# A change to a kernel

A Trainium2 kernel in raw Bass. Each change is traced through the code before it is run; then its result is given, and at the end why.

## The inputs

From the reference program:

~~~python
kernel_name = 'mk_dlrm_tower_d1_rec_r8_cf98f0'
~~~

The reference program's inputs, by name, type and shape:

~~~text
dense_ctx: float32 [1024, 16]
ids: int32 [1024, 39]
tbl_0: float32 [1250, 32]
tbl_1: float32 [12500, 32]
tbl_2: float32 [1000, 32]
tbl_3: float32 [1250, 32]
tbl_4: float32 [1000, 32]
tbl_5: float32 [1000, 32]
tbl_6: float32 [125000, 32]
tbl_7: float32 [1000, 32]
tbl_8: float32 [1250, 32]
tbl_9: float32 [1000, 32]
tbl_10: float32 [1000, 32]
tbl_11: float32 [1000, 32]
tbl_12: float32 [1250, 32]
tbl_13: float32 [12500, 32]
tbl_14: float32 [1250, 32]
tbl_15: float32 [125000, 32]
tbl_16: float32 [1250, 32]
tbl_17: float32 [12500, 32]
tbl_18: float32 [1250, 32]
tbl_19: float32 [1250, 32]
tbl_20: float32 [125000, 32]
tbl_21: float32 [12500, 32]
tbl_22: float32 [1000, 32]
tbl_23: float32 [125000, 32]
tbl_24: float32 [125000, 32]
tbl_25: float32 [1000, 32]
tbl_26: float32 [1000, 32]
tbl_27: float32 [1000, 32]
tbl_28: float32 [1000, 32]
tbl_29: float32 [1000, 32]
tbl_30: float32 [1000, 32]
tbl_31: float32 [1250, 32]
tbl_32: float32 [1000, 32]
tbl_33: float32 [125000, 32]
tbl_34: float32 [125000, 32]
tbl_35: float32 [12500, 32]
tbl_36: float32 [1000, 32]
tbl_37: float32 [12500, 32]
tbl_38: float32 [1000, 32]
W_top1: float32 [208, 512]
b_top1: float32 [512]
W_top2: float32 [512, 256]
b_top2: float32 [256]
W_top3: float32 [256, 1]
L0_rec_W1: float32 [1521, 128]
L0_rec_W2: float32 [2496, 128]
~~~

## The kernel

This version passes the check below. Parts that the changes do not touch are left out, as marked.

~~~python
from contextlib import ExitStack
import concourse.bass as bass
import numpy as np
from concourse import mybir
B = 1024
NF = 39
D = 32
K1 = 128
HALF = K1 // 2
K2 = 128
DC = 16
T1, T2 = 512, 256
P = 128
TILES = B // P
PAIRS = 4
GT = 512
GB = GT // D
QUAD = P // D
PARTS = 3
KX = PARTS * NF
HM = (NF + 1) // 2
GI = 2 * HM
GR = HALF + HM * 2
NPROD = 6
NARR = 4
LEFT = 64
CH = 8
CHUNKS = D // CH
ALU = mybir.AluOpType
ACT = mybir.ActivationFunctionType
BF16 = mybir.dt.bfloat16
F32 = mybir.dt.float32
I32 = mybir.dt.int32
ARRAYS_OF = [(0, 1), (0, 2), (1, 2), (0, 3), (1, 3), (2, 3)]
BASE_SETS = [(0, 1, 3, 10), (0, 4, 15, 20), (0, 6, 14, 27)]
LEFT_STEP = 17
def plan_products():
    fields = [[] for _ in range(NARR)]
    for base in BASE_SETS:
        for turn in range(NF):
            for a in range(NARR):
                fields[a].append((base[a] + turn) % NF)
    step = 0
    used = set()
    while len(fields[0]) < P:
        i, j = step, (step + LEFT_STEP) % NF
        if i not in used and j not in used:
            used |= {i, j}
# ... lines 49 to 62 left out
def loop_tiles(pair):
    return [t for t in range(NPROD) if any(p and p[0] == p[1] for p in pair[t])]
# ... lines 65 to 111 left out
def columns_of(part):
    at, out = 0, {}
    for name, a in part.items():
        out[name] = (at, at + a.shape[1])
        at += a.shape[1]
    return out, at
class Tile:
    def __init__(self, eng, reg, mul, add, slot, known, first=False, last=False):
        self.eng, self.reg, self.mul, self.add, self.known = eng, reg, mul, add, known
        self.slot, self.first, self.last = slot, first, last
        self.turn = None if last else PAIRS - 1 if first else PAIRS - 2
    def linear(self, by, plus):
        if self.reg is None:
            return by * self.add + plus
        key = (by * self.mul, by * self.add + plus)
        if key not in self.known:
            self.known[key] = self.eng.snap(self.reg * key[0] + key[1])
        return self.known[key]
    def pairs(self, q):
        return self.linear(PAIRS, q)
    def starts(self, q, back=1):
        return self.first and q < back
    def tiles(self, n):
        return self.linear(1, n)
def over_tiles(eng, body):
    body(Tile(eng, None, 0, 0, 0, {}, first=True))
    with eng.Fori(0, (TILES - 2) // 2) as it:
        known = {}
        body(Tile(eng, it, 2, 1, 1, known))
        body(Tile(eng, it, 2, 2, 0, known))
    body(Tile(eng, None, 0, TILES - 1, 1, {}, last=True))
def build(nc, ap, out):
# ... lines 144 to 146 left out
    with ExitStack() as ctx:
        def sb(name, shape, dt=F32):
            return ctx.enter_context(nc.sbuf_tensor(name, shape, dt))
        def bank(name):
            return ctx.enter_context(nc.psum_tensor(name, [P, 512], F32))
        def sem(name):
            return ctx.enter_context(nc.semaphore(name))
# ... lines 154 to 170 left out
        x_rest = sb("x_rest", [P, NF, D])
        x_parts = sb("x_parts", [P, D, KX], BF16)
        xt = sb("xt", [KX, 2, P * D], BF16)
# ... lines 174 to 186 left out
        y = sb("y", [1, 2, P])
        ring = [bank(f"ring{i}") for i in range(3)]
        acc = [bank("acc_a"), bank("acc_b")]
        misc = bank("misc")
        gram = ctx.enter_context(nc.psum_tensor("gram", [P, 2, 512], F32))
        def cf(name):
            return const[:, cols[name][0]:cols[name][1]]
        def cb(name):
            return constb[0:KX, cols[name][0]:cols[name][1]]
        s_ids = sem("s_ids")
        s_const = sem("s_const")
        s_wpair = sem("s_wpair")
        s_wlayer2 = sem("s_wlayer2")
        s_wtop = sem("s_wtop")
        s_dense = [sem("s_dense0"), sem("s_dense1")]
        gathered = [sem("gathered0"), sem("gathered1")]
        constb_ready = sem("constb_ready")
        zeroed = sem("zeroed")
        w_step = sem("w_step")
        off_done = sem("off_done")
        w_ready = sem("w_ready")
        ids_copied = sem("ids_copied")
        gather_go = sem("gather_go")
        hi_ready = sem("hi_ready")
        x_split = sem("x_split")
        mid_ready = sem("mid_ready")
        lo_ready = sem("lo_ready")
        xtr_done = sem("xtr_done")
        xt_ready = sem("xt_ready")
        z_done = sem("z_done")
        z2_ready = sem("z2_ready")
# ... lines 218 to 224 left out
        y_out = sem("y_out")
        sel_done = [sem(f"sel_done{j}") for j in range(2 * NARR + 1)]
        array_ready = [sem(f"array_ready{j}") for j in range(2 * NARR)]
        squares_ready = sem("squares_ready")
        prod_ready = [[sem(f"prod_ready{g}{k}") for k in range(NPROD)] for g in range(2)]
        main_done = sem("main_done")
        hidden_ready = [sem("hidden_ready_a"), sem("hidden_ready_b")]
        htt_done = sem("htt_done")
        hx_hidden = sem("hx_hidden")
        xsel_done = sem("xsel_done")
        hx_fields = sem("hx_fields")
        apart_ready = sem("apart_ready")
        gram_done = [sem("gram_done_a"), sem("gram_done_b")]
        m_ready = [sem("m_ready_a"), sem("m_ready_b")]
        g_ready = [sem("g_ready_a"), sem("g_ready_b")]
        block = ctx.enter_context(nc.Block())
        @block.sync
        def _(sp):
            sp.dma_start(ids[:, :, :], ap["ids"].rearrange("(t p) f -> p t f", p=P)).then_inc(s_ids, 16)
            sp.dma_start(const[:, :], ap["const"]).then_inc(s_const, 16)
            sp.dma_start(w_first[:, :, :], ap["w_first"]).then_inc(s_wpair, 16)
            sp.dma_start(w_second[:, :, :], ap["w_second"]).then_inc(s_wpair, 16)
            sp.dma_start(w_layer2[:, :, :], ap["w_layer2"]).then_inc(s_wlayer2, 16)
            sp.dma_start(w_final1[:, :, :], ap["w_final1"]).then_inc(s_wlayer2, 16)
            sp.dma_start(w_top1_z1[0:HALF, :], ap["W_top1"][0:HALF, :]).then_inc(s_wtop, 16)
            sp.dma_start(w_top1_z2[:, :], ap["W_top1"][HALF:HALF + K2, :]).then_inc(s_wtop, 16)
            sp.dma_start(w_top1_z1[HALF:, :], ap["W_top1"][HALF + K2:, :]).then_inc(s_wtop, 16)
            sp.dma_start(w_top2[:, :, :], ap["W_top2"].rearrange("(k p) n -> p k n", p=P)).then_inc(s_wtop, 16)
            sp.dma_start(w_top3[:, :], ap["W_top3"]).then_inc(s_wtop, 16)
            sp.dma_start(b_top1[:, :], ap["b_top1"]).then_inc(s_wtop, 16)
            sp.dma_start(b_top2[:, :], ap["b_top2"]).then_inc(s_wtop, 16)
            def store_y(n):
                sp.wait_ge(y_ready, n.tiles(0))
                slot = 1 - n.slot
                sp.dma_start(out[:, bass.ds(n.linear(P, -P), P)], y[0:1, slot, :]).then_inc(y_out, 16)
            def tile(n):
                if not n.first:
                    store_y(n)
                    sp.wait_ge(y_out, n.linear(16, 0))
                sp.dma_start(z1_dense[HALF:, n.slot, :], ap["dense_t"][:, bass.ds(n.linear(P, 0), P)])\
                  .then_inc(s_dense[n.slot], 16)
            over_tiles(sp, tile)
            store_y(Tile(sp, None, 0, TILES, 0, {}))
            sp.wait_ge(y_out, 16 * TILES)
        @block.gpsimd
        def _(pool):
            pool.wait_ge(s_ids, 16)
            def tile(n):
                if not n.first:
                    pool.wait_ge(x_split, n.tiles(0))
                pool.tensor_copy(ids_now[:, n.slot, :], ids[:, bass.ds(n.tiles(0), 1), :].rearrange("p a f -> p (a f)"))\
                    .then_inc(ids_copied, 1)
                pool.wait_ge(ids_copied, n.tiles(1))
                pool.sem_inc(gather_go, 1)
                for f in range(NF):
                    pool.indirect_dma_start(
                        out=x[:, n.slot, f, :], out_offset=None, in_=ap[f"tbl_{f}"],
                        in_offset=bass.IndirectOffsetOnAxis(ap=ids_now[:, n.slot, f:f + 1], axis=0),
                    ).then_inc(gathered[n.slot], 16)
            over_tiles(pool, tile)
        @block.tensor
        def _(pe):
            def transposes(n, t, c):
                pe.wait_ge(lo_ready, n.tiles(t + 1))
                bf = misc[:, :].bitcast(BF16)
                for i in range(CH):
                    last = nc.tensor.transpose(bf[0:KX, i * P:(i + 1) * P], x_parts[:, c * CH + i, :],
                                               constb[:, cols["ident"][0]:cols["ident"][1]])
                last.then_inc(xtr_done, 1)
            def select(n, q, j):
                slot = (n.slot + q // PAIRS) % 2
                pe.wait_ge(xt_ready, n.pairs(PAIRS * (q // PAIRS) + CHUNKS))
                before = (*array_ready, squares_ready)[j - 3 if j >= 3 else j + 6]
                if j >= 3:
                    pe.wait_ge(before, n.pairs(q + 1))
                elif not n.starts(q):
                    pe.wait_ge(before, n.pairs(q))
                base = (q % PAIRS) * 2 * GT
                if j < 2 * NARR:
                    g, a = divmod(j, NARR)
                    last = nc.tensor.matmul(ring[j % 3][:, :], cb("sel")[:, a * P:(a + 1) * P],
                                            xt[:, slot, base + g * GT:base + (g + 1) * GT], start=True, stop=True)
                else:
                    for g in range(2):
                        last = nc.tensor.matmul(ring[j % 3][g * LEFT:(g + 1) * LEFT, :], cb("sel_left"),
                                                xt[:, slot, base + g * GT:base + (g + 1) * GT], start=True, stop=True)
                last.then_inc(sel_done[j], 1)
            def hidden(n, q, k):
                if k == 0 and not n.starts(q):
                    for g in range(2):
                        pe.wait_ge(hidden_ready[g], n.pairs(q))
                if k == NPROD - 1:
                    pe.wait_ge(squares_ready, n.pairs(q + 1))
                for g in range(2):
                    rows = slice(0, P)
                    if k < NPROD:
                        pe.wait_ge(prod_ready[g][k], n.pairs(q + 1))
                        right = prod[:, q % 2, g, k, :]
                    else:
                        rows = slice(g * LEFT, (g + 1) * LEFT)
                        right = squares[rows, q % 2, :]
                    last = nc.tensor.matmul(acc[g][g * HALF:(g + 1) * HALF, :], w_pair[rows, k, :], right,
                                            start=(k == 0), stop=(k == NPROD))
                if k == NPROD:
                    last.then_inc(main_done, 1)
            def turn_hidden(n, q):
                for g in range(2):
                    pe.wait_ge(hidden_ready[g], n.pairs(q + 1))
                for u in range(QUAD):
                    last = nc.tensor.transpose(misc[:, u * P:(u + 1) * P], hidden_t[:, u * P:(u + 1) * P], cf("ident"))
                last.then_inc(htt_done, 1)
            def turn_fields(n, q):
                for u in range(2 * QUAD):
                    at = q * 2 * GT + (u % 2) * GT + (u // 2) * P
                    last = nc.tensor.matmul(misc[:, u * GI:(u + 1) * GI], xt[:, n.slot, at:at + P], cb("sel_x"),
                                            start=True, stop=True)
                last.then_inc(xsel_done, 1)
            def gram_sums(n, q, g):
                pe.wait_ge(hx_hidden, n.pairs(q + 1))
                pe.wait_ge(hx_fields, n.pairs(q + 1))
                pe.wait_ge(apart_ready, n.pairs(q + 1))
                if g == 1 or not n.starts(q):
                    pe.wait_ge(m_ready[1 - g], n.pairs(q + g))
                    pe.wait_ge(g_ready[1 - g], n.pairs(q + g))
                for u in range(QUAD):
                    last = nc.tensor.matmul(gram[0:GR, u // 2, (u % 2) * QUAD * GI:(u % 2 + 1) * QUAD * GI],
                                            hx[:, q % 2, 2 * u + g, :], x_apart[:, q % 2, 2 * u + g, :],
                                            start=True, stop=True)
                last.then_inc(gram_done[g], 1)
            def layer2(n):
                pe.wait_ge(m_ready[1], n.pairs(0))
                pe.wait_ge(g_ready[1], n.pairs(0))
                for m in range(HM):
                    nc.tensor.matmul(misc[:, 0:P], w_layer2[:, m, :], m_sum[:, m, :],
                                     start=(m == 0), stop=(m == HM - 1))
                for m in range(HM):
                    c = m % 2
                    last = nc.tensor.matmul(misc[c * HALF:(c + 1) * HALF, P:2 * P], w_final1[0:HALF + GI, m, :],
                                            g_sum[:, m, :], start=(m < 2), stop=(m >= HM - 2))
                last.then_inc(z_done, 1)
            def tower1(n):
                slot = 1 - n.slot
                pe.wait_ge(z1_ready, n.tiles(0))
                pe.wait_ge(s_dense[slot], dense_loads(n))
                for c in range(T1 // P):
                    nc.tensor.matmul(misc[:, c * P:(c + 1) * P], w_top1_z2[:, c * P:(c + 1) * P], z2[:, :],
                                     start=True, stop=False)
                    last = nc.tensor.matmul(misc[:, c * P:(c + 1) * P], w_top1_z1[:, c * P:(c + 1) * P],
                                            z1_dense[:, slot, :], start=False, stop=True)
                last.then_inc(h1_done, 1)
            def tower2(n):
                pe.wait_ge(h1_ready, n.tiles(0))
                for c in range(T2 // P):
                    for k in range(T1 // P):
                        last = nc.tensor.matmul(misc[:, c * P:(c + 1) * P], w_top2[:, k, c * P:(c + 1) * P], h1[:, k, :],
                                                start=(k == 0), stop=(k == T1 // P - 1))
                last.then_inc(h2_done, 1)
            def tower3(n):
                pe.wait_ge(h2_ready, n.tiles(0))
                for k in range(T2 // P):
                    last = nc.tensor.matmul(misc[0:1, 0:P], w_top3[:, k:k + 1], h2[:, k, :],
                                            start=(k == 0), stop=(k == T2 // P - 1))
                last.then_inc(y_done, 1)
            def dense_loads(n):
                if n.reg is None:
                    return 16 * ((n.add - 1) // 2 + 1)
                return n.eng.snap(n.reg * 16 + 16 * ((n.add - 1) // 2 + 1))
            pe.wait_ge(w_step, 1)
            for c in range(len(fixed)):
                last = nc.tensor.matmul(misc[:, c * HALF:(c + 1) * HALF],
                                        cf("off")[0:LEFT, c * P:(c + 1) * P], w_pair[0:LEFT, NPROD, :],
                                        start=True, stop=True)
            last.then_inc(off_done, 1)
            pe.wait_ge(constb_ready, 1)
            first = Tile(pe, None, 0, 0, 0, {}, first=True)
            for c in range(CHUNKS):
                if c == 0:
                    pe.wait_ge(w_ready, 1)
                else:
                    pe.wait_ge(xt_ready, c)
                transposes(first, 0, c)
            for j in range(2 * NARR + 1):
                select(first, 0, j)
            pe.wait_ge(s_wlayer2, 32)
            pe.wait_ge(s_wtop, 7 * 16)
            def pair(n, q):
                more = not (n.last and q == PAIRS - 1)
                late = n.first and q == PAIRS - 1
                turn = q == n.turn
                tower = not n.first
                def ahead(*js):
                    if more and not late:
                        for j in js:
                            select(n, q + 1, j)
                if not n.starts(q, back=2):
                    gram_sums(n, q - 2, 1)
                ahead(0, 1, 2)
                if not n.starts(q):
                    turn_hidden(n, q - 1)
                hidden(n, q, 0)
                ahead(3, 4)
                hidden(n, q, 1)
                if turn:
                    pe.wait_ge(hx_hidden, n.pairs(q))
                    transposes(n, 1, 0)
                elif tower and q == 3:
                    pe.wait_ge(hx_hidden, n.pairs(q))
                    tower2(n)
                hidden(n, q, 2)
                ahead(5, 6, 7)
                if tower and q == 1:
                    pe.wait_ge(hx_hidden, n.pairs(q))
                    layer2(n)
                if turn:
                    pe.wait_ge(xt_ready, n.pairs(CHUNKS + 1))
                    transposes(n, 1, 1)
                hidden(n, q, 3)
                if not n.starts(q):
                    gram_sums(n, q - 1, 0)
                if tower and q == 1:
                    pe.wait_ge(z2_ready, n.tiles(0))
                elif turn:
                    pe.wait_ge(xt_ready, n.pairs(CHUNKS + 2))
                elif tower and q == 3:
                    pe.wait_ge(h2_ready, n.tiles(0))
                elif n.starts(q):
                    pe.wait_ge(xt_ready, CHUNKS)
                else:
                    pe.wait_ge(hx_hidden, n.pairs(q))
                turn_fields(n, q)
                hidden(n, q, 4)
                if tower and q == 1:
                    pe.wait_ge(hx_fields, n.pairs(q + 1))
                    tower1(n)
                if turn:
                    pe.wait_ge(hx_fields, n.pairs(q + 1))
                    transposes(n, 1, 2)
                if tower and q == 3:
                    pe.wait_ge(hx_fields, n.pairs(q + 1))
                    tower3(n)
                ahead(8)
                hidden(n, q, 5)
                if turn:
                    pe.wait_ge(xt_ready, n.pairs(CHUNKS + 3))
                    transposes(n, 1, 3)
                hidden(n, q, 6)
                if late:
                    for j in range(2 * NARR + 1):
                        select(n, q + 1, j)
            def tile(n):
                for q in range(PAIRS):
                    pair(n, q)
            over_tiles(pe, tile)
            end = Tile(pe, None, 0, TILES, 0, {})
            turn_hidden(end, -1)
            gram_sums(end, -2, 1)
            gram_sums(end, -1, 0)
            gram_sums(end, -1, 1)
            layer2(end)
            pe.wait_ge(z2_ready, end.tiles(0))
            tower1(end)
            tower2(end)
            tower3(end)
        @block.scalar
        def _(act):
            copy = ACT.Copy
            act.wait_ge(s_const, 16)
            nc.scalar.activation(constb[:, :], const[:, 0:sel_cols], copy).then_inc(constb_ready, 1)
            def parts_of(slot, k):
                return x_parts[:, :, k * NF:(k + 1) * NF].rearrange("p d f -> p f d")
            def split_hi(n, t):
                slot = (n.slot + t) % 2
                act.wait_ge(gathered[slot], gather_count(n, t))
                if not n.starts(t):
                    act.wait_ge(xtr_done, n.pairs(PAIRS * t))
                nc.scalar.activation(parts_of(slot, 0), x[:, slot, :, :], copy).then_inc(hi_ready, 1)
            def gather_count(n, t):
                if n.reg is None:
                    return 16 * NF * ((n.add + t) // 2 + 1)
                return n.eng.snap(n.reg * (16 * NF) + 16 * NF * ((n.add + t) // 2 + 1))
            def split_mid(n, t):
                act.wait_ge(x_split, n.tiles(t + 2))
                nc.scalar.activation(parts_of(0, 1), x_rest[:, :, :], copy).then_inc(mid_ready, 1)
            def keep_transposes(n, t, c):
                slot = (n.slot + t) % 2
                act.wait_ge(xtr_done, n.pairs(PAIRS * t + c + 1))
                bf = misc[:, :].bitcast(BF16)[0:KX, :].rearrange("p (d b) -> p b d", d=CH)
                to = xt[:, slot, :].rearrange("p (b d) -> p b d", d=D)[:, :, c * CH:(c + 1) * CH]
                nc.scalar.activation(to, bf, copy).then_inc(xt_ready, 1)
            def keep_array(n, q, j):
                act.wait_ge(sel_done[j], n.pairs(q + 1))
                if j < 2 * NARR:
                    g, a = divmod(j, NARR)
                    if not n.starts(q):
                        act.wait_ge(prod_ready[g][NPROD - 1], n.pairs(q))
                    nc.scalar.activation(arrays[:, g, a, :], ring[j % 3][:, :], copy).then_inc(array_ready[j], 1)
                else:
                    if not n.starts(q, back=2):
                        act.wait_ge(main_done, n.pairs(q - 1))
                    nc.scalar.activation(squares[:, q % 2, :], ring[j % 3][:, :], ACT.Square)\
                        .then_inc(squares_ready, 1)
            def keep_hidden(n, q):
                act.wait_ge(main_done, n.pairs(q + 1))
                for g in range(2):
                    rows = slice(g * HALF, (g + 1) * HALF)
                    nc.scalar.activation(hidden_t[rows, :], acc[g][rows, :], copy).then_inc(hidden_ready[g], 1)
            def keep_turned_hidden(n, q):
                act.wait_ge(htt_done, n.pairs(q + 1))
                nc.scalar.activation(hx[:, q % 2, :, 0:HALF], misc[:, :].rearrange("p (u j) -> p u j", j=HALF), copy)\
                    .then_inc(hx_hidden, 1)
            def keep_fields(n, q):
                act.wait_ge(xsel_done, n.pairs(q + 1))
                nc.scalar.activation(hx[:, q % 2, :, HALF:GR],
                                     misc[:, 0:2 * QUAD * GI].rearrange("p (u i) -> p u i", i=GI), copy)\
                    .then_inc(hx_fields, 1)
            def keep_m(n, q, g):
                act.wait_ge(gram_done[g], n.pairs(q + 1))
                src = gram[0:HALF, :, 0:2 * QUAD * GI].rearrange("p h (b i) -> p h b i", i=GI)
                at = (q % PAIRS) * 2 * GB + g * GB
                for par in range(2):
                    to = m_sum[par * HALF:(par + 1) * HALF, :, at:at + GB].rearrange("p m (h b) -> p h b m", h=2)
                    last = nc.scalar.activation(to, src[:, :, :, par * HM:(par + 1) * HM], copy)
                last.then_inc(m_ready[g], 1)
            def keep_z(n):
                act.wait_ge(z_done, n.tiles(0))
                nc.scalar.activation(z1_odd[:, :], misc[HALF:P, P:2 * P], copy)
                nc.scalar.activation(z1_dense[0:HALF, 1 - n.slot, :], misc[0:HALF, P:2 * P], copy)
                nc.scalar.activation(z2[:, :], misc[:, 0:P], copy).then_inc(z2_ready, 1)
            def relu1(n):
                act.wait_ge(h1_done, n.tiles(0))
                for c in range(T1 // P):
                    last = nc.scalar.activation(h1[:, c, :], misc[:, c * P:(c + 1) * P], ACT.Relu,
                                                bias=b_top1[:, c:c + 1])
                last.then_inc(h1_ready, 1)
            def relu2(n):
                act.wait_ge(h2_done, n.tiles(0))
                for c in range(T2 // P):
                    last = nc.scalar.activation(h2[:, c, :], misc[:, c * P:(c + 1) * P], ACT.Relu,
                                                bias=b_top2[:, c:c + 1])
                last.then_inc(h2_ready, 1)
            def keep_y(n):
                act.wait_ge(y_done, n.tiles(0))
                nc.scalar.activation(y[0:1, 1 - n.slot, :], misc[0:1, 0:P], copy).then_inc(y_ready, 1)
            first = Tile(act, None, 0, 0, 0, {}, first=True)
            split_hi(first, 0)
            split_mid(first, 0)
            for c in range(CHUNKS):
                keep_transposes(first, 0, c)
            for j in range(2 * NARR + 1):
                keep_array(first, 0, j)
            act.wait_ge(s_wtop, 7 * 16)
            def pair(n, q):
                more = not (n.last and q == PAIRS - 1)
                late = n.first and q == PAIRS - 1
                turn = q == n.turn
                tower = not n.first
                start = n.turn is not None and q == n.turn - 1
                def ahead(*js):
                    if more and not late:
                        for j in js:
                            keep_array(n, q + 1, j)
                if not n.starts(q):
                    keep_hidden(n, q - 1)
                ahead(0, 1, 2)
                if not n.starts(q):
                    keep_turned_hidden(n, q - 1)
                ahead(3, 4)
                if not n.starts(q, back=2):
                    keep_m(n, q - 2, 1)
                if turn:
                    keep_transposes(n, 1, 0)
                elif tower and q == 3:
                    relu2(n)
                ahead(5)
                if start and not n.first:
                    split_hi(n, 1)
                if turn:
                    keep_transposes(n, 1, 1)
                ahead(6, 7)
                if tower and q == 1:
                    keep_z(n)
                keep_fields(n, q)
                if not n.starts(q):
                    keep_m(n, q - 1, 0)
                if tower and q == 1:
                    relu1(n)
                if turn:
                    keep_transposes(n, 1, 2)
                if tower and q == 3:
                    keep_y(n)
                ahead(8)
                if turn:
                    keep_transposes(n, 1, 3)
                if start and n.first:
                    split_hi(n, 1)
                if start:
                    split_mid(n, 1)
                if late:
                    for j in range(2 * NARR + 1):
                        keep_array(n, q + 1, j)
            def tile(n):
                for q in range(PAIRS):
                    pair(n, q)
            over_tiles(act, tile)
            end = Tile(act, None, 0, TILES, 0, {})
            keep_hidden(end, -1)
            keep_turned_hidden(end, -1)
            keep_m(end, -2, 1)
            keep_m(end, -1, 0)
            keep_m(end, -1, 1)
            keep_z(end)
            relu1(end)
            relu2(end)
            keep_y(end)
        @block.vector
        def _(dve):
            nc.vector.memset(g_sum[:, :, :], 0.0).then_inc(zeroed, 1)
            nc.vector.memset(y[:, :, :], 0.0).then_inc(x_split, 1)
            dve.wait_ge(s_const, 16)
            dve.wait_ge(s_wpair, 32)
            steps = 0
            for k in range(NPROD, -1, -1):
                nc.vector.tensor_scalar(w_second[:, k, :], w_second[:, k, :], cf("second")[:, k:k + 1], None, ALU.mult)\
                  .then_inc(zeroed, 1)
                steps += 1
                dve.wait_ge(zeroed, steps + 1)
                nc.vector.scalar_tensor_tensor(out=w_pair[:, k, :], in0=w_first[:, k, :], scalar=cf("first")[:, k:k + 1],
                                               in1=w_second[:, k, :], op0=ALU.mult, op1=ALU.add).then_inc(w_step, 1)
            dve.wait_ge(off_done, 1)
            dve.wait_ge(w_step, NPROD + 1)
            for c, k in enumerate(fixed):
                last = nc.vector.tensor_tensor(w_pair[:, k, :], w_pair[:, k, :], misc[:, c * HALF:(c + 1) * HALF], ALU.add)
            last.then_inc(w_ready, 1)
            def parts_of(k):
                return x_parts[:, :, k * NF:(k + 1) * NF].rearrange("p d f -> p f d")
            def split_rest(n, t):
                slot = (n.slot + t) % 2
                dve.wait_ge(hi_ready, n.tiles(t + 1))
                nc.vector.tensor_tensor(x_rest[:, :, :], x[:, slot, :, :], parts_of(0), ALU.subtract)\
                  .then_inc(x_split, 1)
            def split_lo(n, t):
                dve.wait_ge(mid_ready, n.tiles(t + 1))
                nc.vector.tensor_tensor(parts_of(2), x_rest[:, :, :], parts_of(1), ALU.subtract).then_inc(lo_ready, 1)
            def multiply(n, q, g, *ks):
                for k in ks:
                    a, b = ARRAYS_OF[k]
                    dve.wait_ge(array_ready[g * NARR + a], n.pairs(q + 1))
                    dve.wait_ge(array_ready[g * NARR + b], n.pairs(q + 1))
                    if not n.starts(q, back=2):
                        dve.wait_ge(main_done, n.pairs(q - 1))
                    nc.vector.tensor_tensor(prod[:, q % 2, g, k, :], arrays[:, g, a, :], arrays[:, g, b, :], ALU.mult)\
                      .then_inc(prod_ready[g][k], 1)
            def set_apart(n, q):
                dve.wait_ge(hx_fields, n.pairs(q + 1))
                src = hx[:, q % 2, :, HALF:GR]
                mask = cf("mask").rearrange("p (b i) -> p b i", i=GI)
                for b in range(QUAD):
                    last = nc.vector.tensor_tensor(
                        x_apart[:, q % 2, :, b * GI:(b + 1) * GI], src,
                        mask[:, b:b + 1, :].to_broadcast([P, 2 * QUAD, GI]), ALU.mult)
                last.then_inc(apart_ready, 1)
            def keep_g(n, q, g):
                dve.wait_ge(gram_done[g], n.pairs(q + 1))
                src = gram[HALF:GR, :, 0:2 * QUAD * GI].rearrange("p h (b i) -> p h b i", i=GI)
                at = (q % PAIRS) * 2 * GB + g * GB
                for par in range(2):
                    to = g_sum[par * HALF:par * HALF + GI, :, at:at + GB].rearrange("p m (h b) -> p h b m", h=2)
                    last = nc.vector.tensor_copy(to, src[:, :, :, par * HM:(par + 1) * HM])
                last.then_inc(g_ready[g], 1)
            def add_z1(n):
                dve.wait_ge(z2_ready, n.tiles(0))
                z1 = z1_dense[0:HALF, 1 - n.slot, :]
                nc.vector.tensor_tensor(z1, z1, z1_odd[:, :], ALU.add)\
                  .then_inc(z1_ready, 1)
            first = Tile(dve, None, 0, 0, 0, {}, first=True)
            split_rest(first, 0)
            split_lo(first, 0)
            for g in range(2):
                multiply(first, 0, g, *range(NPROD))
            def pair(n, q):
                more = not (n.last and q == PAIRS - 1)
                late = n.first and q == PAIRS - 1
                turn = q == n.turn
                tower = not n.first
                start = n.turn is not None and q == n.turn - 1
                def ahead(g, *ks):
                    if more and not late:
                        multiply(n, q + 1, g, *ks)
                ahead(0, 0)
                if not n.starts(q, back=2):
                    keep_g(n, q - 2, 1)
                ahead(0, 1, 2)
                if turn:
                    split_lo(n, 1)
                if start and not n.first:
                    split_rest(n, 1)
                ahead(0, 3, 4, 5)
                ahead(1, *range(NPROD))
                if tower and q == 1:
                    add_z1(n)
                if not n.starts(q):
                    keep_g(n, q - 1, 0)
                set_apart(n, q)
                if start and n.first:
                    split_rest(n, 1)
                if late:
                    for g in range(2):
                        multiply(n, q + 1, g, *range(NPROD))
            def tile(n):
                for q in range(PAIRS):
                    pair(n, q)
            over_tiles(dve, tile)
            end = Tile(dve, None, 0, TILES, 0, {})
            keep_g(end, -2, 1)
            keep_g(end, -1, 0)
            keep_g(end, -1, 1)
            add_z1(end)
def kernel(**inputs):
    import concourse.bacc as bacc
    from concourse.bass_utils import run_bass_kernel_spmd
    def rows(a):
        return np.asarray(a)
    _, pair, left = plan_products()
    w1 = rows(inputs["L0_rec_W1"]).reshape(NF, NF, K1)
    w_first = np.zeros((P, NPROD + 1, HALF), np.float32)
    w_second = np.zeros((P, NPROD + 1, HALF), np.float32)
    placed = [(t, r, p) for t in range(NPROD) for r, p in enumerate(pair[t]) if p]
    placed += [(NPROD, r + c, p) for r, p in enumerate(left) for c in (0, LEFT)]
    for t, r, (i, j) in placed:
        w_first[r, t] = w1[i, j, :HALF]
        w_second[r, t] = w1[j, i, :HALF]
    w2 = rows(inputs["L0_rec_W2"]).reshape(NF, HALF, K2)
    w_layer2 = np.zeros((P, HM, K2), np.float32)
    w_final1 = np.zeros((P, HM, HALF), np.float32)
# ... lines 759 to 778 left out
    ap = {k: nc.dram_tensor(f"in_{k}", a.shape, mybir.dt.from_np(a.dtype), kind="ExternalInput").ap()
          for k, a in arrays.items()}
    out = nc.dram_tensor("out", (1, B), F32, kind="ExternalOutput").ap()
# ... lines 782 to 785 left out
~~~

## The check

Each version is built for the chip and then run in the instruction-level simulator with its race detector on. The run must end, and the outputs must be finite and agree with the reference within bounds. A version can fail by a data race, a semaphore race, a deadlock, NaN or inf, wrong values, a read of memory that it has not written, or a refusal by the build. The simulator fills memory that was never written with NaN and refuses most reads of bytes that still belong to an earlier tile. The race detector takes semaphore waits and drains, with what follows from them, as order. Queue order serves between TensorE's matmuls and transposes, except in the row-tile case below; on another engine it does not order a compute instruction's write after an earlier compute instruction's read, whatever the distance. It also counts as data races, when nothing orders them, two engines on one PSUM bank and 32-partition quadrant, reads included; two matmuls from different row tiles of one tiling mode into one bank and quadrant; and two Pool instructions in which different Q7 cores both read or both write the same 16 partitions, the cores being counted from each operand's start partition. A wait on an engine's compute instruction covers its earlier compute instructions. Most reads of SBUF or PSUM bytes last written under another tensor's name are refused, padding included.

## Change 1, to the kernel above

~~~diff
--- before.py
+++ after.py
@@ -26,6 +26,7 @@
 LEFT = 64
 CH = 8
 CHUNKS = D // CH
+HEAD_FIELDS = [(0, 17), (17, 32), (32, NF)]
 ALU = mybir.AluOpType
 ACT = mybir.ActivationFunctionType
 BF16 = mybir.dt.bfloat16
@@ -200,6 +201,7 @@
         s_wtop = sem("s_wtop")
         s_dense = [sem("s_dense0"), sem("s_dense1")]
         gathered = [sem("gathered0"), sem("gathered1")]
+        head_gathered = [sem(f"head_gathered{k}") for k in range(len(HEAD_FIELDS))]
         constb_ready = sem("constb_ready")
         zeroed = sem("zeroed")
         w_step = sem("w_step")
@@ -207,6 +209,10 @@
         w_ready = sem("w_ready")
         ids_copied = sem("ids_copied")
         gather_go = sem("gather_go")
+        head_hi = sem("head_hi")
+        head_rest = sem("head_rest")
+        head_mid = sem("head_mid")
+        head_lo = sem("head_lo")
         hi_ready = sem("hi_ready")
         x_split = sem("x_split")
         mid_ready = sem("mid_ready")
@@ -237,6 +243,8 @@
         gram_done = [sem("gram_done_a"), sem("gram_done_b")]
         m_ready = [sem("m_ready_a"), sem("m_ready_b")]
         g_ready = [sem("g_ready_a"), sem("g_ready_b")]
+        def chunk_bank(n, c):
+            return (ring[c] if n.first and c < 3 else misc)[:, :].bitcast(BF16)
         block = ctx.enter_context(nc.Block())
         @block.sync
         def _(sp):
@@ -277,16 +285,19 @@
                 pool.wait_ge(ids_copied, n.tiles(1))
                 pool.sem_inc(gather_go, 1)
                 for f in range(NF):
+                    done = gathered[n.slot]
+                    if n.first:
+                        done = head_gathered[[f < hi for lo, hi in HEAD_FIELDS].index(True)]
                     pool.indirect_dma_start(
                         out=x[:, n.slot, f, :], out_offset=None, in_=ap[f"tbl_{f}"],
                         in_offset=bass.IndirectOffsetOnAxis(ap=ids_now[:, n.slot, f:f + 1], axis=0),
-                    ).then_inc(gathered[n.slot], 16)
+                    ).then_inc(done, 16)
             over_tiles(pool, tile)
         @block.tensor
         def _(pe):
             def transposes(n, t, c):
                 pe.wait_ge(lo_ready, n.tiles(t + 1))
-                bf = misc[:, :].bitcast(BF16)
+                bf = chunk_bank(n, c)
                 for i in range(CH):
                     last = nc.tensor.transpose(bf[0:KX, i * P:(i + 1) * P], x_parts[:, c * CH + i, :],
                                                constb[:, cols["ident"][0]:cols["ident"][1]])
@@ -397,11 +408,8 @@
             last.then_inc(off_done, 1)
             pe.wait_ge(constb_ready, 1)
             first = Tile(pe, None, 0, 0, 0, {}, first=True)
+            pe.wait_ge(w_ready, 1)
             for c in range(CHUNKS):
-                if c == 0:
-                    pe.wait_ge(w_ready, 1)
-                else:
-                    pe.wait_ge(xt_ready, c)
                 transposes(first, 0, c)
             for j in range(2 * NARR + 1):
                 select(first, 0, j)
@@ -416,15 +424,29 @@
                     if more and not late:
                         for j in js:
                             select(n, q + 1, j)
+                def behind(*js):
+                    if late:
+                        for j in js:
+                            select(n, q + 1, j)
                 if not n.starts(q, back=2):
                     gram_sums(n, q - 2, 1)
                 ahead(0, 1, 2)
                 if not n.starts(q):
                     turn_hidden(n, q - 1)
                 hidden(n, q, 0)
+                if late:
+                    pe.wait_ge(array_ready[6], n.pairs(q + 1))
+                    transposes(n, 1, 0)
+                    pe.wait_ge(array_ready[7], n.pairs(q + 1))
+                    transposes(n, 1, 1)
                 ahead(3, 4)
                 hidden(n, q, 1)
-                if turn:
+                if late:
+                    pe.wait_ge(squares_ready, n.pairs(q + 1))
+                    transposes(n, 1, 2)
+                    pe.wait_ge(hx_hidden, n.pairs(q))
+                    transposes(n, 1, 3)
+                elif turn:
                     pe.wait_ge(hx_hidden, n.pairs(q))
                     transposes(n, 1, 0)
                 elif tower and q == 3:
@@ -435,7 +457,7 @@
                 if tower and q == 1:
                     pe.wait_ge(hx_hidden, n.pairs(q))
                     layer2(n)
-                if turn:
+                elif turn and not late:
                     pe.wait_ge(xt_ready, n.pairs(CHUNKS + 1))
                     transposes(n, 1, 1)
                 hidden(n, q, 3)
@@ -443,6 +465,8 @@
                     gram_sums(n, q - 1, 0)
                 if tower and q == 1:
                     pe.wait_ge(z2_ready, n.tiles(0))
+                elif late:
+                    pe.wait_ge(xt_ready, n.pairs(CHUNKS + 4))
                 elif turn:
                     pe.wait_ge(xt_ready, n.pairs(CHUNKS + 2))
                 elif tower and q == 3:
@@ -452,32 +476,33 @@
                 else:
                     pe.wait_ge(hx_hidden, n.pairs(q))
                 turn_fields(n, q)
+                behind(0, 1, 2)
                 hidden(n, q, 4)
                 if tower and q == 1:
                     pe.wait_ge(hx_fields, n.pairs(q + 1))
                     tower1(n)
-                if turn:
+                elif turn and not late:
                     pe.wait_ge(hx_fields, n.pairs(q + 1))
                     transposes(n, 1, 2)
-                if tower and q == 3:
+                elif tower and q == 3:
                     pe.wait_ge(hx_fields, n.pairs(q + 1))
                     tower3(n)
                 ahead(8)
+                behind(3, 4)
                 hidden(n, q, 5)
-                if turn:
+                if turn and not late:
                     pe.wait_ge(xt_ready, n.pairs(CHUNKS + 3))
                     transposes(n, 1, 3)
+                behind(5, 6)
                 hidden(n, q, 6)
-                if late:
-                    for j in range(2 * NARR + 1):
-                        select(n, q + 1, j)
+                behind(7, 8)
             def tile(n):
                 for q in range(PAIRS):
                     pair(n, q)
             over_tiles(pe, tile)
             end = Tile(pe, None, 0, TILES, 0, {})
+            gram_sums(end, -2, 1)
             turn_hidden(end, -1)
-            gram_sums(end, -2, 1)
             gram_sums(end, -1, 0)
             gram_sums(end, -1, 1)
             layer2(end)
@@ -492,23 +517,28 @@
             nc.scalar.activation(constb[:, :], const[:, 0:sel_cols], copy).then_inc(constb_ready, 1)
             def parts_of(slot, k):
                 return x_parts[:, :, k * NF:(k + 1) * NF].rearrange("p d f -> p f d")
+            def split_head(k):
+                a, b = HEAD_FIELDS[k]
+                act.wait_ge(head_gathered[k], 16 * (b - a))
+                nc.scalar.activation(parts_of(0, 0)[:, a:b, :], x[:, 0, a:b, :], copy).then_inc(head_hi, 1)
+                act.wait_ge(head_rest, k + 1)
+                nc.scalar.activation(parts_of(0, 1)[:, a:b, :], x_rest[:, a:b, :], copy).then_inc(head_mid, 1)
             def split_hi(n, t):
                 slot = (n.slot + t) % 2
                 act.wait_ge(gathered[slot], gather_count(n, t))
-                if not n.starts(t):
-                    act.wait_ge(xtr_done, n.pairs(PAIRS * t))
+                act.wait_ge(xtr_done, n.pairs(PAIRS * t))
                 nc.scalar.activation(parts_of(slot, 0), x[:, slot, :, :], copy).then_inc(hi_ready, 1)
             def gather_count(n, t):
                 if n.reg is None:
-                    return 16 * NF * ((n.add + t) // 2 + 1)
-                return n.eng.snap(n.reg * (16 * NF) + 16 * NF * ((n.add + t) // 2 + 1))
+                    return 16 * NF * ((n.add + t + 1) // 2)
+                return n.eng.snap(n.reg * (16 * NF) + 16 * NF * ((n.add + t + 1) // 2))
             def split_mid(n, t):
-                act.wait_ge(x_split, n.tiles(t + 2))
+                act.wait_ge(x_split, n.tiles(t + 1))
                 nc.scalar.activation(parts_of(0, 1), x_rest[:, :, :], copy).then_inc(mid_ready, 1)
             def keep_transposes(n, t, c):
                 slot = (n.slot + t) % 2
                 act.wait_ge(xtr_done, n.pairs(PAIRS * t + c + 1))
-                bf = misc[:, :].bitcast(BF16)[0:KX, :].rearrange("p (d b) -> p b d", d=CH)
+                bf = chunk_bank(n, c)[0:KX, :].rearrange("p (d b) -> p b d", d=CH)
                 to = xt[:, slot, :].rearrange("p (b d) -> p b d", d=D)[:, :, c * CH:(c + 1) * CH]
                 nc.scalar.activation(to, bf, copy).then_inc(xt_ready, 1)
             def keep_array(n, q, j):
@@ -566,10 +596,10 @@
                 act.wait_ge(y_done, n.tiles(0))
                 nc.scalar.activation(y[0:1, 1 - n.slot, :], misc[0:1, 0:P], copy).then_inc(y_ready, 1)
             first = Tile(act, None, 0, 0, 0, {}, first=True)
-            split_hi(first, 0)
-            split_mid(first, 0)
-            for c in range(CHUNKS):
-                keep_transposes(first, 0, c)
+            for k in range(len(HEAD_FIELDS)):
+                split_head(k)
+            keep_transposes(first, 0, 0)
+            keep_transposes(first, 0, 2)
             for j in range(2 * NARR + 1):
                 keep_array(first, 0, j)
             act.wait_ge(s_wtop, 7 * 16)
@@ -581,6 +611,10 @@
                 start = n.turn is not None and q == n.turn - 1
                 def ahead(*js):
                     if more and not late:
+                        for j in js:
+                            keep_array(n, q + 1, j)
+                def behind(*js):
+                    if late:
                         for j in js:
                             keep_array(n, q + 1, j)
                 if not n.starts(q):
@@ -595,33 +629,35 @@
                     keep_transposes(n, 1, 0)
                 elif tower and q == 3:
                     relu2(n)
+                if late:
+                    keep_transposes(n, 1, 2)
                 ahead(5)
                 if start and not n.first:
                     split_hi(n, 1)
-                if turn:
+                if turn and not late:
                     keep_transposes(n, 1, 1)
                 ahead(6, 7)
+                if start and not n.first:
+                    split_mid(n, 1)
                 if tower and q == 1:
                     keep_z(n)
                 keep_fields(n, q)
+                behind(0, 1)
                 if not n.starts(q):
                     keep_m(n, q - 1, 0)
                 if tower and q == 1:
                     relu1(n)
-                if turn:
+                if turn and not late:
                     keep_transposes(n, 1, 2)
                 if tower and q == 3:
                     keep_y(n)
                 ahead(8)
-                if turn:
+                if turn and not late:
                     keep_transposes(n, 1, 3)
                 if start and n.first:
                     split_hi(n, 1)
-                if start:
                     split_mid(n, 1)
-                if late:
-                    for j in range(2 * NARR + 1):
-                        keep_array(n, q + 1, j)
+                behind(2, 3, 4, 5, 6, 7, 8)
             def tile(n):
                 for q in range(PAIRS):
                     pair(n, q)
@@ -639,7 +675,7 @@
         @block.vector
         def _(dve):
             nc.vector.memset(g_sum[:, :, :], 0.0).then_inc(zeroed, 1)
-            nc.vector.memset(y[:, :, :], 0.0).then_inc(x_split, 1)
+            nc.vector.memset(y[:, :, :], 0.0).then_inc(zeroed, 1)
             dve.wait_ge(s_const, 16)
             dve.wait_ge(s_wpair, 32)
             steps = 0
@@ -647,7 +683,7 @@
                 nc.vector.tensor_scalar(w_second[:, k, :], w_second[:, k, :], cf("second")[:, k:k + 1], None, ALU.mult)\
                   .then_inc(zeroed, 1)
                 steps += 1
-                dve.wait_ge(zeroed, steps + 1)
+                dve.wait_ge(zeroed, steps + 2)
                 nc.vector.scalar_tensor_tensor(out=w_pair[:, k, :], in0=w_first[:, k, :], scalar=cf("first")[:, k:k + 1],
                                                in1=w_second[:, k, :], op0=ALU.mult, op1=ALU.add).then_inc(w_step, 1)
             dve.wait_ge(off_done, 1)
@@ -657,13 +693,27 @@
             last.then_inc(w_ready, 1)
             def parts_of(k):
                 return x_parts[:, :, k * NF:(k + 1) * NF].rearrange("p d f -> p f d")
+            def split_head(k):
+                a, b = HEAD_FIELDS[k]
+                last = k == len(HEAD_FIELDS) - 1
+                dve.wait_ge(head_hi, k + 1)
+                nc.vector.tensor_tensor(x_rest[:, a:b, :], x[:, 0, a:b, :], parts_of(0)[:, a:b, :], ALU.subtract)\
+                  .then_inc(head_rest, 1)
+                dve.wait_ge(head_mid, k + 1)
+                nc.vector.tensor_tensor(parts_of(2)[:, a:b, :], x_rest[:, a:b, :], parts_of(1)[:, a:b, :], ALU.subtract)\
+                  .then_inc(lo_ready if last else head_lo, 1)
+            def keep_transposes(n, t, c):
+                dve.wait_ge(xtr_done, n.pairs(PAIRS * t + c + 1))
+                bf = chunk_bank(n, c)[0:KX, :].rearrange("p (d b) -> p b d", d=CH)
+                to = xt[:, (n.slot + t) % 2, :].rearrange("p (b d) -> p b d", d=D)[:, :, c * CH:(c + 1) * CH]
+                nc.vector.tensor_copy(to, bf).then_inc(xt_ready, 1)
             def split_rest(n, t):
                 slot = (n.slot + t) % 2
-                dve.wait_ge(hi_ready, n.tiles(t + 1))
+                dve.wait_ge(hi_ready, n.tiles(t))
                 nc.vector.tensor_tensor(x_rest[:, :, :], x[:, slot, :, :], parts_of(0), ALU.subtract)\
                   .then_inc(x_split, 1)
             def split_lo(n, t):
-                dve.wait_ge(mid_ready, n.tiles(t + 1))
+                dve.wait_ge(mid_ready, n.tiles(t))
                 nc.vector.tensor_tensor(parts_of(2), x_rest[:, :, :], parts_of(1), ALU.subtract).then_inc(lo_ready, 1)
             def multiply(n, q, g, *ks):
                 for k in ks:
@@ -697,8 +747,10 @@
                 nc.vector.tensor_tensor(z1, z1, z1_odd[:, :], ALU.add)\
                   .then_inc(z1_ready, 1)
             first = Tile(dve, None, 0, 0, 0, {}, first=True)
-            split_rest(first, 0)
-            split_lo(first, 0)
+            for k in range(len(HEAD_FIELDS)):
+                split_head(k)
+            keep_transposes(first, 0, 1)
+            keep_transposes(first, 0, 3)
             for g in range(2):
                 multiply(first, 0, g, *range(NPROD))
             def pair(n, q):
@@ -714,19 +766,23 @@
                 if not n.starts(q, back=2):
                     keep_g(n, q - 2, 1)
                 ahead(0, 1, 2)
-                if turn:
-                    split_lo(n, 1)
                 if start and not n.first:
                     split_rest(n, 1)
                 ahead(0, 3, 4, 5)
-                ahead(1, *range(NPROD))
+                if late:
+                    keep_transposes(n, 1, 1)
+                    keep_transposes(n, 1, 3)
+                ahead(1, 0, 1, 2, 3)
+                if not n.starts(q):
+                    keep_g(n, q - 1, 0)
+                ahead(1, 4, 5)
                 if tower and q == 1:
                     add_z1(n)
-                if not n.starts(q):
-                    keep_g(n, q - 1, 0)
                 set_apart(n, q)
                 if start and n.first:
                     split_rest(n, 1)
+                if start:
+                    split_lo(n, 1)
                 if late:
                     for g in range(2):
                         multiply(n, q + 1, g, *range(NPROD))
~~~

### Trace

1. The hunks in order.
   - `HEAD_FIELDS`: three field ranges, 17 + 15 + 7 = 39.
   - New semaphores: `head_gathered[0..2]`, `head_hi`, `head_rest`, `head_mid`, `head_lo`. `chunk_bank` picks `ring[0..2]` or `misc`.
   - Pool: tile 0's gathers signal `head_gathered[k]` in place of `gathered[0]`.
   - PE head: four transposes run without `xt_ready` waits between them, in ring0, ring1, ring2 and misc.
   - PE `pair`: in `late` the transposes and selects are placed anew; `end` swaps `gram_sums(end, -2, 1)` and `turn_hidden`.
   - ACT: `split_head` added; new `gather_count`; `split_hi` loses its `starts` test; `split_mid` waits for `n.tiles(t + 1)`; chunks 0 and 2 stay on ACT for tile 0; `late` reordered.
   - DVE: the `y` memset signals `zeroed`, not `x_split`; `split_head` and `keep_transposes` added; `split_rest` and `split_lo` wait one less; `keep_g` and `split_lo` moved.

2. Head gathers. For f = 0..16 the `index(True)` expression gives 0, for 17..31 it gives 1, for 32..38 it gives 2. The waits are 16·17 = 272, 240 and 112, each the full total of its own semaphore, so no partial DMA count can satisfy one. This closes.

3. `gathered` after tile 0 leaves it. Tile m sits in slot m % 2. `(m + 1) // 2` gives 1 for m = 1, 1 for m = 2, 2 for m = 3, and 4 for m = 7. Tile 2 is now the first on `gathered[0]`, with 624. The loop forms give it + 1 (add 1, t 1) and it + 2 (add 2, t 1), which match.

4. Head split. ACT writes hi0 (`head_hi` 1); DVE waits for 1, writes rest0 (`head_rest` 1); ACT waits for 1, writes mid0; DVE waits for `head_mid` 1, writes lo0. Ranges 1 and 2 repeat this, and the last lo goes to `lo_ready`. PE's wait for `lo_ready` 1 covers DVE's earlier writes and, through `head_mid` 3, ACT's. All 117 columns are written. No cycle arises here.

5. `zeroed`: two memsets plus `steps`, so the wait for `steps + 2` is exact. DVE's `off_done` needs PE, which needs only `w_step` 1. The `y` memset is ordered before `keep_y` through ACT's `head_rest` waits.

6. Head transposes. PE waits for `w_ready` 1, so DVE's read of misc from the `off` product is over before chunk 3 writes misc. Chunks 0 to 2 go to ring banks with no earlier user. ACT reads ring0 and ring2, DVE reads ring1 and misc, each after `xtr_done` c + 1. Do the two incrementers of `xt_ready` make its wait ambiguous? `select(first, 0, j)` waits for 4 and exactly four increments precede it, so all four copies are complete, and ring0 is free for select 0. The `xt` writes take different d columns. DVE may read bf16 from PSUM and write it to SBUF, which the PSUM page of the Trainium skill allows.

7. Who increments `x_split` now? Before the change there were the `y` memset, `split_rest(first, 0)`, then one per later tile. After it, the memset reads `.then_inc(zeroed, 1)`. `split_rest(first, 0)` is replaced by `split_head`, whose subtract ends in `.then_inc(head_rest, 1)`, and whose second one goes to `lo_ready` or `head_lo`. The only `x_split` increment left is in `split_rest`, whose first call is `split_rest(first, 1)` in tile 0 at q = 2.

8. Who waits on it? The Pool block keeps `if not n.first: pool.wait_ge(x_split, n.tiles(0))`. For tile 1, with reg it = 0, mul 2 and add 1, `linear(1, 0)` gives 2·0 + 1 = 1. Before the change the memset met this at once. Now Pool needs x_split ≥ 1 before it copies `ids_now` slot 1 and issues tile 1's gathers.

9. The other side. `split_rest(first, 1)` first runs `dve.wait_ge(hi_ready, n.tiles(t))`, which is 1. `hi_ready` has one incrementer, `split_hi`; the head uses `head_hi`. `split_hi(first, 1)` waits for `gathered[1]` ≥ 624. `gathered[1]` is raised only by Pool's gathers of slot-1 tiles, the first of which is tile 1. The chain is closed: Pool tile 1 ← x_split 1 ← DVE `split_rest` ← hi_ready 1 ← ACT `split_hi` ← gathered[1] ← Pool tile 1.

10. Could a left-out line raise `x_split`? The four omitted ranges within the module's front and `build` hold constants, shapes and semaphore declarations, and the engine bodies are printed whole. The DVE body holds all former increments, so nothing unseen is left to supply one.

11. A second symptom agrees. `split_mid(first, 1)` waits for `x_split` ≥ `n.tiles(2)` = 2. Even if tile 1's gathers ran, `split_rest(first, 1)` would bring it to 1 only, and ACT would stop there, with DVE in `split_lo` waiting for `mid_ready` 1. Both unchanged Pool counts and this new count assume one increment for tile 0 that the code does not make.

12. Anything earlier? Up to q = 2 of tile 0 the new order is `keep_g(n, q - 1, 0)` between DVE multiplies, with its wait on `gram_done[0]`. PE issues that gram after hidden 3; its products k = 3 for both groups come from multiplies before the moved `keep_g`. The gram's `m_ready[1]` and `g_ready[1]` waits concern q - 2, issued earlier. `select` 7 needs `array_ready[4]`, which ACT supplies after `sel_done`; no DVE product past `ahead(1, 0, 1, 2, 3)` is needed. This closes, with no race.

13. The `late` block (transposes into ring0 after `array_ready[6]`, ring1 after `array_ready[7]`, ring2 after `squares_ready`, misc after `hx_hidden`) lets each bank's last reader finish, but PE's `lo_ready` wait for 2 there is never met, so it is not reached.

14. Weighing: the head itself traces clean. The certain event on every schedule is the cycle of steps 8 and 9, met in tile 0 at q = 2, reinforced by step 11. The forecast is that Pool stands at `x_split`, ACT at `gathered[1]`, DVE at `hi_ready` and PE at `lo_ready`, so the run never ends.

Verdict before the run: it deadlocks (chance of passing: 2 in 100).

### Result

The version deadlocked.

~~~text
DeadlockException: Deadlock detected!
simulate(): machine quiescent with 17 timeline(s) still parked — deadlock:
  core 0 I-2689: parked on SemWait { wait: SyncWait { sync_type: semaphore, id: 108, ant_name: Some("gathered1"), wait_mode: sem_ge_imm, wait_value: Some(624), wait_reg: None }, receive_overhead_ns: 4 }
  core 0 I-3580: parked on SemWait { wait: SyncWait { sync_type: semaphore, id: 123, ant_name: Some("hi_ready"), wait_mode: sem_ge_imm, wait_value: Some(1), wait_reg: None }, receive_overhead_ns: 7 }
  core 0 I-4387: parked on SemWait { wait: SyncWait { sync_type: semaphore, id: 137, ant_name: Some("y_ready"), wait_mode: sem_ge_reg, wait_value: None, wait_reg: Some("SP_tmp_73") }, receive_overhead_ns: 0 }
  core 0 I-4392: parked on SemWait { wait: SyncWait { sync_type: semaphore, id: 124, ant_name: Some("x_split"), wait_mode: sem_ge_reg, wait_value: None, wait_reg: Some("Pool_tmp_242") }, receive_overhead_ns: 8 }
[cut]
~~~

## Trying a fix

Step 9 found this cycle: the message shows `gathered1` at 624, `hi_ready` at 1, SP's register wait on `y_ready` and Pool's register wait on `x_split`; the rest is cut. Tile 0 must supply one `x_split`, as `split_mid` counts. Pool must wait one lower, keeping tile 1's gathers ahead.

~~~diff
--- before.py
+++ after.py
@@ -280,5 +280,5 @@
             def tile(n):
                 if not n.first:
-                    pool.wait_ge(x_split, n.tiles(0))
+                    pool.wait_ge(x_split, n.tiles(-1))
                 pool.tensor_copy(ids_now[:, n.slot, :], ids[:, bass.ds(n.tiles(0), 1), :].rearrange("p a f -> p (a f)"))\
                     .then_inc(ids_copied, 1)
@@ -522,5 +522,5 @@
                 act.wait_ge(head_gathered[k], 16 * (b - a))
                 nc.scalar.activation(parts_of(0, 0)[:, a:b, :], x[:, 0, a:b, :], copy).then_inc(head_hi, 1)
-                act.wait_ge(head_rest, k + 1)
+                act.wait_ge(*((x_split, 1) if k == len(HEAD_FIELDS) - 1 else (head_rest, k + 1)))
                 nc.scalar.activation(parts_of(0, 1)[:, a:b, :], x_rest[:, a:b, :], copy).then_inc(head_mid, 1)
             def split_hi(n, t):
@@ -699,5 +699,5 @@
                 dve.wait_ge(head_hi, k + 1)
                 nc.vector.tensor_tensor(x_rest[:, a:b, :], x[:, 0, a:b, :], parts_of(0)[:, a:b, :], ALU.subtract)\
-                  .then_inc(head_rest, 1)
+                  .then_inc(x_split if last else head_rest, 1)
                 dve.wait_ge(head_mid, k + 1)
                 nc.vector.tensor_tensor(parts_of(2)[:, a:b, :], x_rest[:, a:b, :], parts_of(1)[:, a:b, :], ALU.subtract)\
~~~

The last head subtract makes `x_split` 1 and tile m's `split_rest` makes it m + 1, as `split_mid` expects. Pool's tile 1 waits for 0; tile n waits for n - 1, so tile n - 2 has left `x` and its gathers have finished with `ids_now`. The `late` block now runs for the first time; its bank waits and the `xt_ready` count of 8 appear sound. A hidden race there is the main risk. Chance of passing: 87 in 100.

The patched version passed the check.

The run bears out that the cycle is gone and that the `late` orders pass in the simulator; the patched version was not run on a chip. It cures the fault and gives up nothing of the change. No run tested the three hunks apart. "Tile 0 must supply one `x_split`" and "Pool must wait one lower" are too strong: the `y` memset could give that count with Pool's line unchanged and the `zeroed` wait back at `steps + 1`, though tile 2's gathers would then wait for tile 1's subtract.

## Why change 1 failed

The rule comes from the code: a wait's count must be reached by increments that do not depend on that wait. Before the change the memset of `y` was that increment for Pool's tile 1, and `split_rest(first, 0)` was the one for tile 2; the change took both off `x_split`. A chip would hang too, since the Trainium skill's hang page names unsatisfiable semaphore waits as a cause.

The trace in hindsight. Steps 7 to 9 decided it, and the message confirms that ring.

Step 14 is false in "PE at `lo_ready`", and step 13 gives the same reason. ACT stops in tile 0's q = 2, so `keep_hidden(n, 2)` never runs. PE at q = 3 meets `turn_hidden(n, 2)` first, whose `hidden_ready` wait needs 3 while 2 have come. The printed part of the message does not show PE.

Step 10 is false in "four omitted ranges": the module's front and `build` have six. Its account of their contents is partly a guess, but the engine bodies are printed.

Step 11's second fault is real in the code, but the failing run did not reach it; in the patched version two increments meet its wait for 2. Its last sentence is wrong about Pool: that unchanged line counted two lost increments, the memset's and tile 0's, and its wait for tile 1 had rested on the memset's. The later `late` orders are borne out by that version's simulator pass.

To carry over. When a prologue gets its own semaphores, or an initial increment is moved to another one, recount every remaining wait on the old semaphore in all engines, beginning with the first trip after the prologue, and check that its increment does not depend on that wait.
